# A change to a kernel

A Trainium2 kernel in raw Bass. Each change is traced through the code before it is run; then its result is given, and at the end why.

## The inputs

From the reference program:

~~~python
kernel_name = 'mk_gnn_resnorm_d1_gnn_r8_f1b6d4'
~~~

The reference program's inputs, by name, type and shape:

~~~text
x: float32 [6250, 128]
src: int32 [200000]
dst: int32 [200000]
L0_gnn_Wq: float32 [2, 128, 128]
L0_gnn_bq: float32 [2, 128]
L0_gnn_Wk: float32 [2, 128, 128]
L0_gnn_bk: float32 [2, 128]
L0_gnn_Wv: float32 [2, 128, 128]
L0_gnn_bv: float32 [2, 128]
L0_gnn_Wo: float32 [2, 128, 128]
L0_gnn_bo: float32 [2, 128]
L0_gnn_Wpos: float32 [2, 128, 128]
L0_gnn_bpos: float32 [2, 128]
L0_gnn_Wdeg: float32 [2, 1, 128]
L0_gnn_bdeg: float32 [2, 128]
L0_gnn_ln1_g: float32 [2, 128]
L0_gnn_ln1_b: float32 [2, 128]
L0_gnn_ln2_g: float32 [2, 128]
L0_gnn_ln2_b: float32 [2, 128]
L0_gnn_W1: float32 [2, 128, 512]
L0_gnn_b1: float32 [2, 512]
L0_gnn_W2: float32 [2, 512, 128]
L0_gnn_b2: float32 [2, 128]
~~~

## The kernel

This version passes the check below. Parts that the changes do not touch are left out, as marked.

~~~python
# ... lines 1 to 3 stand in the diff
ALU = mybir.AluOpType
ACT = mybir.ActivationFunctionType
AX_X = mybir.AxisListType.X
F32 = mybir.dt.float32
I32 = mybir.dt.int32
BF16 = mybir.dt.bfloat16
U8 = mybir.dt.uint8
P = 128
N, D, H, L, FF, E = 6250, 128, 8, 2, 512, 200000
HD = D // H
NT = -(-N // P)
NP = NT * P
LAST = N - (NT - 1) * P
T = 8
CH = T * P
# ... lines 19 to 24 stand in the diff
NW = (N - 1) // HALF + 1
QROWS = (NW - 1) * HALF + P
MW = D + H
# ... lines 28 to 34 stand in the diff
RING_KV = 3
WORK = 5
CPT = -(-P * E // (N * CH))
LAG = 1
HG = 32
RUN = 8
RUNS = 10
HSTEPS = NC * T // HG
HEAD_START = 8
# ... lines 44 to 51 left out
NB = 6
JB = NT - NB
CA = CPT * JB + LAG
TB = 7
# ... lines 56 to 58 left out
RING_W = 32
AHEAD = 8
HELD_B = 3
ST = 40
# ... lines 63 to 65 left out
START_MAX = EDGE_TILES - ST
# ... lines 67 to 79 left out
UNITS = unit_order()
NU = len(UNITS)
CHUNK_AT = [u for u, (what, _) in enumerate(UNITS) if what == "chunk"]
BLOCK_AT = [u for u, (what, _) in enumerate(UNITS) if what == "block"]
assert all(b - a > 2 for a, b in zip(BLOCK_AT, BLOCK_AT[1:]))
def is_block(u):
# ... lines 86 to 91 stand in the diff
POS = [TILES.index(j) for j in range(NT)]
NODE_EVERY = 8
# ... lines 94 to 129 left out
def at(slots, u):
    return slots[u] if u < len(slots) else []
# ... lines 132 to 144 stand in the diff
FILL_AT = {f: k for k, f in enumerate(FILL_ORDER)}
def node_banks():
# ... lines 147 to 152 left out
def graph_transformer(nc, x, src, dst, Wq, bq, Wk, bk, Wv, bv, Wo, bo, Wpos, bpos, Wdeg, bdeg,
                      ln1_g, ln1_b, ln2_g, ln2_b, W1, b1, W2, b2, out):
    with ExitStack() as ctx:
        def sb(name, shape, dt=F32):
            return ctx.enter_context(nc.sbuf_tensor(name, shape, dt))
        def semaphore(name):
# ... lines 159 to 165 stand in the diff
        arena = sb("arena", [P, ARENA])
# ... lines 167 to 173 stand in the diff
        q_win = sb("q_win", [P, 2, D])
        att = sb("att", [P, 2, T, H])
        att_ok = sb("att_ok", [P, T, H])
# ... lines 177 to 183 left out
        wz_next = sb("wz_next", [P, QKV])
# ... lines 185 to 192 stand in the diff
        any_idx = sb("any_idx", [P, T], I32)
        any_dst = sb("any_dst", [P, T], I32)
        any_rel = sb("any_rel", [P, T])
        any_win = sb("any_win", [P, 2], I32)
        any_base = sb("any_base", [P, 1])
# ... lines 198 to 207 stand in the diff
        one_tile = sb("one_tile", [P, 2 * ST], BF16)
# ... lines 209 to 211 left out
        def part_of(n):
            words[0] += n
            return arena[:, words[0] - n:words[0]]
        acc = part_of(RING_W * MW).rearrange("p (w m) -> p w m", m=MW)
        acc_b = part_of(HELD_B * MW).rearrange("p (w m) -> p w m", m=MW)
# ... lines 217 to 233 left out
        acc_all = accf.rearrange("p (w m) -> p w m", m=MW)
# ... lines 235 to 237 left out
        wz, zeros, win_words, valid, pass_words, n_over = (
            part_of(n) for n in (QKV, D, 2 * NW, NT, NC, NT + 1))
# ... lines 240 to 253 left out
        n_hot_s, n_hot_d = ([n_hot[:, (o + i * w) * HG // 2:(o + (i + 1) * w) * HG // 2].bitcast(BF16).rearrange(
# ... lines 255 to 262 stand in the diff
        msg = [scratch[:, 5 * CH + i * T * MW:5 * CH + (i + 1) * T * MW].rearrange("p (t m) -> p t m", t=T)
               for i in range(2)]
        in_acc = NW * MW // QKV
        def first_qkv(lo, hi):
            mem, first = (accf, 0) if lo < in_acc else (scratch, in_acc)
# ... lines 268 to 276 left out
        deg, dev, sq, one = (deg_w[:, i * NT:(i + 1) * NT] for i in range(4))
        hist = kv_ring[:].rearrange("p a b c -> p (a b c)").bitcast(BF16)
        n_lo, n_hi = P * HG, NT * HG
# ... lines 280 to 285 stand in the diff
        fold_rep = [early[:, i * P:(i + 1) * P] for i in range(4)]
        fold_t = [early[:, (4 + l) * P:(5 + l) * P] for l in range(L)]
        free = WORK * 2 * P
        edge_r = early[0:NS, free:free + SEG]
        plan_r, plan_h = (early[0:NS, free + SEG + i * CH:free + SEG + (i + 1) * CH].bitcast(BF16) for i in range(2))
        place_cols = early[:, free + 2 * SEG:free + 2 * SEG + 3 * P].rearrange("p (i k) -> p i k", i=3)
        tile_firsts = early[0:NS, free + 2 * SEG + 3 * P:free + 2 * SEG + 3 * P + SEG // P]
        block_firsts, tiles_before = (early[0:NS, o:o + NB] for o in range(free + 2 * SEG + 3 * P + SEG // P, free + 2 * SEG + 3 * P + SEG // P + 2 * NB, NB))
        o_less = free + 2 * SEG + 3 * P + SEG // P + 2 * NB
        is_before = early[0:NS, o_less:o_less + NB * SEG // P].rearrange("p (i k) -> p i k", i=NB)
        seg_dst = scratch[0:NS, 0:SEG].bitcast(I32)
        seg_src = scratch[0:NS, SEG:2 * SEG]
        plan_l = scratch[0:NS, 2 * SEG:2 * SEG + CH].bitcast(BF16)
        psum = ctx.enter_context(nc.psum_tensor("psum", [P, 8, 512], F32))
        q_edge = [psum[:, i, :] for i in range(2)]
        edge_sum = psum[:, 2, 0:MW]
        ex = psum[:, 3, 0:T * H].rearrange("p (t h) -> p t h", t=T)
        apart = [psum[:, 4 + i, :] for i in range(2)]
# ... lines 304 to 309 stand in the diff
            return psum[:, 6 + m % 2, :]
        bank_use, bank_order = node_banks()
        weights_in, x_in = semaphore("weights_in"), semaphore("x_in")
        src_any_in, seg_dst_in, seg_src_in = semaphore("src_any_in"), semaphore("seg_dst_in"), semaphore("seg_src_in")
# ... lines 314 to 321 stand in the diff
        x_padded, digits_ready = semaphore("x_padded"), semaphore("digits_ready")
# ... lines 323 to 326 left out
        early_norm, early_t, early_h, early_mm, early_copy = (
            semaphore(f"early_{n}") for n in ("norm", "t", "h", "mm", "copy"))
        pos_turned, pos_copied, w_folded, w_copied = (semaphore(n) for n in ("pos_turned", "pos_copied", "w_folded", "w_copied"))
# ... lines 330 to 336 stand in the diff
        sort_placed, sort_read, sort_dug, sort_out = (
            semaphore(f"sort_{n}") for n in ("placed", "read", "dug", "out"))
# ... lines 339 to 342 left out
        plan_in = [semaphore(f"plan_in{i}") for i in range(ROWS)]
        plan_ones = semaphore("plan_ones")
        q_in = [semaphore(f"q_in{i}") for i in range(2)]
        apart_made, apart_read, spread = semaphore("apart_made"), semaphore("apart_read"), semaphore("spread")
        prod_ready, score_raw, score_mid, score_ready = (
            semaphore(n) for n in ("prod_ready", "score_raw", "score_mid", "score_ready"))
        exp_ready, den_ready, msg_ready = semaphore("exp_ready"), semaphore("den_ready"), semaphore("msg_ready")
        edge_summed, acc_added = semaphore("edge_summed"), semaphore("acc_added")
# ... lines 351 to 355 left out
        own_step, own_score, own_exp, own_msg = (semaphore(f"own_{n}") for n in ("step", "score", "exp", "msg"))
        node_mm = {name: semaphore(f"node_{name}") for name in BANKED.values()}
        den_step, mean_ready, mean_col, res_added = (semaphore(n) for n in ("den_step", "mean_ready", "mean_col", "res_added"))
        stat_step, stat_ready, norm_log, norm_step, norm_ready, norm_row = (
            semaphore(n) for n in ("stat_step", "stat_ready", "norm_log", "norm_step", "norm_ready", "norm_row"))
# ... lines 361 to 393 left out
        def fill(n, what, h):
            l, u = divmod(n, NU)
            return l * len(FILL_ORDER) + FILL_AT[what, u, h]
        def unit(l, u):
            return l * NU + u
        def chunk_unit(m):
# ... lines 400 to 407 stand in the diff
            for to, what in ((n_src, src), (n_dst, dst)):
                e.dma_start(to, what[COUNT_C * CH:EP].rearrange("(p k) -> p k", p=P)).then_inc(counted_in, 16)
            e.dma_start(src_idx[:], src.rearrange("(p k) -> p k", p=P)).then_inc(src_any_in, 16)
            e.dma_start(seg_src.bitcast(I32), src.rearrange("(p k) -> p k", p=NS)).then_inc(seg_src_in, 16)
# ... lines 412 to 446 left out
        def wait_tables(e, l, of):
            if l == 0:
                for queue in range(2):
                    e.wait_ge(tables_out[2 * of + queue], 16 * len([g for g in groups if g[0] % 2 == queue]))
            else:
                for s in range(WORK):
                    e.wait_ge((kv_out, q_out)[of][s], 16 * layer_uses(s))
# ... lines 454 to 461 stand in the diff
            e.wait_ge(sort_out, 16 * (s + 1))
            if m >= 2:
                e.wait_ge(apart_made, fill(block_unit(m - 2), "hot", 1) + 1)
# ... lines 465 to 475 left out
        def load_queries(e, l, u):
            n = unit(l, u)
            what, i = UNITS[u]
# ... lines 479 to 486 stand in the diff
        def sort_sync(e, s, k):
            if k == 0:
                if s >= 1:
                    e.wait_ge(sort_digit, 8 * s)
                first = e.value_load(start_tile[0:1, s:s + 1], min_val=0, max_val=START_MAX)
# ... lines 492 to 530 left out
        def sync_edges(e):
            e.wait_ge(plan_out, 48)
# ... lines 533 to 538 stand in the diff
                wait_tables(e, l, 0)
# ... lines 540 to 588 left out
        def tensor_first(e):
# ... lines 590 to 610 left out
            for i, bank in enumerate(FOLD_BANKS):
                e.matmul(psum[:, bank, 0:QKV], fold_rep[i], w_raw[:, i % L, :], start=True, stop=True).then_inc(wz_sum, 1)
            for l in range(L):
                e.wait_ge(pos_copied, l + 1)
# ... lines 615 to 629 stand in the diff
            for i in range(tile, NT + 1):
# ... lines 631 to 635 left out
        def plan_of(e, n):
            l, u = divmod(n, NU)
            what, i = UNITS[u]
# ... lines 639 to 655 left out
        def gather_rows(e, n, i):
# ... lines 657 to 659 left out
            to = fill_bank(e, fill(n, "rows", i))
            for t in range(2 * i, min(2 * i + 2, TB)):
                mm = e.matmul(to[:, t % 2 * 2 * D:(t % 2 + 1) * 2 * D], hot_source[:, t * P:(t + 1) * P], source_rows[:, t, :],
                              start=True, stop=True)
# ... lines 664 to 678 stand in the diff
            if what == "turn":
                place_by_edge(e, n, h)
            elif what == "hot":
                edge_by_place(e, n, h)
            elif what == "source":
# ... lines 684 to 694 stand in the diff
            for t in ts:
                m = e.matmul(q_edge[f % 2][:, (t - ts[0]) * P:(t - ts[0] + 1) * P], hotT[n % 2][:, t * P:(t + 1) * P],
                             q_win[:, n % 2, :], start=True, stop=True)
# ... lines 698 to 709 stand in the diff
            if h == 1:
                m.then_inc(edge_summed, 1)
        def sort_tensor(e, s, k):
# ... lines 713 to 716 left out
            ps = node_bank(m)
# ... lines 718 to 738 left out
        def node_tensor(e, l, j, k, held):
# ... lines 740 to 743 left out
            ps = node_bank(m)
            row, col, g, qkv, own, tiny = ws(j)
            bank_free(e, m, held)
            i = POS[j]
            done = node_mm[name]
# ... lines 749 to 763 stand in the diff
                e.transpose(ps[:, 0:P], row, ident[:]).then_inc(done, 1)
# ... lines 765 to 828 left out
        def scalar_first(e):
            e.dma_start(seg_dst, dst.rearrange("(p k) -> p k", p=NS)).then_inc(seg_dst_in, 16)
            chunks = dst.rearrange("(a c n) -> a c n", a=1, n=CH)
            e.dma_start(first_i[0:1, :].unsqueeze(2), chunks[:, :, 0:1], allow_slow_non_contiguous=True).then_inc(bounds_in, 16)
# ... lines 833 to 842 stand in the diff
            e.wait_ge(place_turned, 1)
            e.copy(places[:].rearrange("p i k -> p (i k)"), psum[:, 7, 0:3 * P]).then_inc(place_ready, 1)
            e.wait_ge(digits_ready, 2)
            for g in range(4):
                e.wait_ge(seg_turned, g + 1)
# ... lines 848 to 855 stand in the diff
            for l in range(L):
                e.wait_ge(w_folded, l + 1)
                e.copy(w_qkv[:, l, :], psum[:, l, 0:QKV]).then_inc(w_copied, 1)
            e.wait_ge(first_stats, 1)
            e.wait_ge(weights_ready, 2)
            for i in range(NT + 2):
                early_scalar(e, i)
                if i == PLAN_AT:
# ... lines 864 to 878 stand in the diff
            if m >= 1:
                e.wait_ge(msg_ready, block_unit(m - 1) + 1)
            k = fill(n, "rows", i)
            ts = range(2 * i, min(2 * i + 2, TB))
            e.wait_ge(apart_made, k + 1)
            e.copy(kv_block[:, ts[0]:ts[-1] + 1, :].rearrange("p t d -> p (t d)"), apart[k % 2][:, 0:len(ts) * 2 * D]
                   ).then_inc(apart_read, 1)
        def scalar_fill(e, l, what, u, h):
# ... lines 887 to 893 stand in the diff
                    e.wait_ge(edge_summed, n - 1)
                one_hots(e, hot[n % 2].rearrange("p t j -> p (t j)"), n, "hot", h)
            elif what == "source":
# ... lines 897 to 899 left out
        def make_exp(e, l, u):
            n = unit(l, u)
            ts = tiles_of(u)
# ... lines 903 to 923 left out
        def node_scale(e, l, j, i):
# ... lines 925 to 927 left out
            e.activation(tiny[:, 8:9], tiny[:, 7:8], ACT.Ln, bias=small[:, 0:1]).then_inc(norm_log, 1)
# ... lines 929 to 935 stand in the diff
        def node_scalar(e, l, j, k, held):
            row, col, g, qkv, own, tiny = ws(j)
            i = nth(l, j, "")
            def ps(name):
# ... lines 940 to 1048 left out
        def full_cells(e):
# ... lines 1050 to 1052 left out
            e.tensor_reduce(n_over[0:NB, NT:NT + 1], n_over[0:NB, 0:NT], AX_X, ALU.add).then_inc(count_step, 1)
        def plan_chunks(e, step):
            shift = HALF.bit_length() - 1
# ... lines 1056 to 1061 stand in the diff
            step(e.tensor_copy, wide, passes)
            step(e.tensor_scalar, passes, wide, 1.0, None, ALU.add)
# ... lines 1064 to 1067 left out
            late, found = one_row[:, 3, 0:len(turns)], one_row[:, 2, :]
# ... lines 1069 to 1072 left out
            ahead = one_row[:, 1, :].rearrange("p (c two) -> p c two", two=2)
# ... lines 1074 to 1079 left out
            step(e.tensor_copy, found[:, NB + 8:2 * NB + 8], start_tile[:])
            step(e.tensor_tensor, found[:, 8:8 + NB - 1], found[:, NB + 9:2 * NB + 8], found[:, NB + 8:2 * NB + 7], ALU.subtract)
# ... lines 1082 to 1123 stand in the diff
                step(e.tensor_tensor, square.bitcast(I32), value[:], value[:], ALU.mult)
                step(e.tensor_scalar, digit.bitcast(I32), square.bitcast(I32), 255, None, ALU.bitwise_and)
                step(e.tensor_copy, of[4], digit.bitcast(I32))
                step(e.tensor_tensor, digit.bitcast(I32), square.bitcast(I32), digit.bitcast(I32), ALU.subtract)
                if i == 2:
# ... lines 1129 to 1134 stand in the diff
            e.tensor_scalar(src_digits[1], src_idx[:], P.bit_length() - 1, None, ALU.logical_shift_right).then_inc(digits_ready, 1)
            e.wait_ge(digits_ready, 2)
# ... lines 1137 to 1139 left out
        def vector_first(e):
# ... lines 1141 to 1184 left out
            for s in range(HEAD_START, HSTEPS):
                hist_step(e, s)
                if s == HEAD_START:
                    plan_starts(e, step)
# ... lines 1189 to 1196 stand in the diff
            e.wait_ge(deg_got, 1)
# ... lines 1198 to 1252 left out
        def make_messages(e, l, u):
# ... lines 1254 to 1260 left out
            e.tensor_tensor(msg[n % 2][:, 0:ts, 0:D].rearrange("p t (h d) -> p t h d", d=HD),
                            values.rearrange("p t (h d) -> p t h d", d=HD),
                            ex[:, 0:ts].unsqueeze(3).to_broadcast([P, ts, H, HD]), ALU.mult).then_inc(msg_ready, 1)
        def add_sums(e, l, u):
            n = unit(l, u)
# ... lines 1266 to 1279 stand in the diff
            if i % OB:
                e.tensor_tensor(row, row, edge_sum, ALU.add).then_inc(acc_added, 1)
# ... lines 1282 to 1422 left out
        def vector_edges(e):
# ... lines 1424 to 1428 left out
            for l in range(L):
                slots = node_steps(l)
                make_products(e, l, 0)
                for slot in range(slots_of(l)):
# ... lines 1433 to 1442 left out
                    for j, k in at(slots, slot):
                        node_vector(e, l, j, k)
# ... lines 1445 to 1463 stand in the diff
            e.iota(win_rows[:, :, 1], pattern=[[1, NW]], base=0, channel_multiplier=0).then_inc(pool_step, 1)
# ... lines 1465 to 1471 stand in the diff
                            channel_multiplier=-1).then_inc(sort_tables, 1)
# ... lines 1473 to 1482 stand in the diff
                e.wait_ge(msg_ready, chunk_unit(m - RING_KV) + 1)
            for t in range(T):
# ... lines 1485 to 1668 left out
~~~

## The check

Each version is built for the chip and then run in the instruction-level simulator with its race detector on. The run must end, and the outputs must be finite and agree with the reference within bounds. A version can fail by a data race, a semaphore race, a deadlock, NaN or inf, wrong values, a read of memory that it has not written, or a refusal by the build. The simulator fills memory that was never written with NaN and refuses most reads of bytes that still belong to an earlier tile.

## Change 1, to the kernel above

~~~diff
--- before.py
+++ after.py
@@ -1,3 +1,4 @@
+import itertools
 from contextlib import ExitStack
 import concourse.bass as bass
 from concourse import mybir
@@ -19,6 +20,9 @@
 NC = -(-E // CH)
 EP = NC * CH
 HALF = P // 2
+GROUP = 16
+PIECES = HALF // GROUP
+HALF_CH = CH // 2
 SEG = 2 * CH
 NS = EP // SEG
 DIST = 5
@@ -28,7 +32,6 @@
 FC = FF // P
 QKV = 3 * D
 FAR = 1 << 14
-OUTSIDE = 255.0
 ROWS = 4
 LIMIT = 50.0
 EPS = 1e-5
@@ -86,6 +89,8 @@
     return 0 <= u < NU and UNITS[u][0] == "block"
 def tiles_of(u):
     return TB if is_block(u) else T
+def parts_of(u):
+    return 2 if is_block(u) else 1
 def last_unit(j):
     return CHUNK_AT[min(CPT * (j + 1), CA - 1)] if j < JB else BLOCK_AT[(j - JB) * OB + OB - 1]
 TILES = sorted(range(NT), key=lambda j: (last_unit(j), j))
@@ -132,13 +137,14 @@
 def slots_of(l):
     return max(2 * NU + 2, len(node_steps(l)))
 def unit_fills():
-    fills = {-1: [("turn", u, h) for u in range(2) for h in range(2)]}
+    fills = {-1: [("turn", u, h) for u in range(2) for h in range(parts_of(u))]}
     for u in range(NU):
         ahead = [("source", u + 3, h) for h in range(2) if is_block(u + 3)]
-        turn = [[("turn", u + 2, h)] if u + 2 < NU else [] for h in range(2)]
+        turn = [("turn", u + 2, h) for h in range(parts_of(u + 2))] if u + 2 < NU else []
+        hot = [("hot", u, h) for h in range(parts_of(u))]
         rows = [[("rows", u + 2, i)] if is_block(u + 2) else [] for i in range(4)]
-        fills[2 * u] = turn[0] + rows[0] + turn[1] + rows[1] + ahead
-        fills[2 * u + 1] = [("hot", u, 0)] + rows[2] + [("hot", u, 1)] + rows[3]
+        fills[2 * u] = turn[:1] + rows[0] + turn[1:] + rows[1] + ahead
+        fills[2 * u + 1] = hot[:1] + rows[2] + hot[1:] + rows[3]
     return fills
 FILLS = unit_fills()
 FILL_ORDER = [f for u in range(-1, 2 * NU) for f in FILLS[u]]
@@ -159,7 +165,7 @@
             return ctx.enter_context(nc.semaphore(name))
         kv_table = [nc.dram_tensor(f"kv_table{l}", [NP, 2 * D], F32).ap() for l in range(L)]
         q_table = [nc.dram_tensor(f"q_table{l}", [QROWS, D], F32).ap() for l in range(L)]
-        plan_table = nc.dram_tensor("plan_table", [3, EP], BF16).ap()
+        plan_table = nc.dram_tensor("plan_table", [NC, 6, HALF_CH], BF16).ap()
         win_table = nc.dram_tensor("win_table", [NW, 2], I32).ap()
         sorted_table = nc.dram_tensor("sorted_table", [NB, 2 * NT, 3, P], BF16).ap()
         x_all = sb("x_all", [P, NT, D])
@@ -167,7 +173,7 @@
         kv_ring = sb("kv_ring", [P, RING_KV, T, 2 * D])
         scratch = sb("scratch", [P, 5 * CH + 2 * T * MW])
         src_idx = sb("src_idx", [P, NC * T], I32)
-        plan_mem = sb("plan_mem", [P, ROWS, CH], BF16)
+        plan_mem = sb("plan_mem", [P, ROWS, HALF_CH], BF16)
         plan = plan_mem[:]
         places = sb("places", [P, 3, P], BF16)
         place, place_source, place_target = (places[:, i, :] for i in range(3))
@@ -185,8 +191,7 @@
         cols = sb("cols", [P, L, 8 + FC])
         rows = sb("rows", [1, L, 2, D])
         ident = sb("ident", [P, P])
-        down = sb("down", [P, P])
-        up = sb("up", [P, P])
+        fold = sb("fold", [P, HALF])
         ones = sb("ones", [P, P])
         irregular = sb("irregular", [1, 1], I32)
         steps = sb("steps", [1, 1], I32)
@@ -198,10 +203,14 @@
         iota = sb("iota", [P, P])
         part = sb("part", [P, 1])
         part_1 = sb("part_1", [P, 1])
+        part_64 = sb("part_64", [P, 1])
         small = sb("small", [P, 1])
         window = sb("window", [1, NC], I32)
         deg_z = sb("deg_z", [P, NT])
-        window_ring = sb("window_ring", [1, NC], I32)
+        block_ring = sb("block_ring", [1, 2, CA], I32)
+        in_block = sb("in_block", [P, 2, CA])
+        query_rows = sb("query_rows", [1, CA, PIECES], I32)
+        group_rows = sb("group_rows", [1, PIECES])
         start_tile = sb("start_tile", [1, NB], I32)
         iota_rep = sb("iota_rep", [P, P, RUNS], BF16)
         before = sb("before", [P, P], BF16)
@@ -255,8 +264,7 @@
             "p (a v g) -> p a v g", v=w, g=run) for i in range(2)] for o, w, run in ((0, NT, RUN_HI), (2 * NT, NB, RUN)))
         first_i, last_i, base_i = (by_chunk[:, i, :].bitcast(I32) for i in range(3))
         one_row = by_chunk[:, 3:7, :]
-        seg_base = sb("seg_base", [P, 4])
-        place_tmp = sb("place_tmp", [P, 2])
+        place_tmp = sb("place_tmp", [P, 9])
         hot = [scratch[:, i * CH:(i + 1) * CH].rearrange("p (t j) -> p t j", t=T) for i in range(2)]
         hotT = [scratch[:, (2 + i) * CH:(3 + i) * CH] for i in range(2)]
         prod = scratch[:, 4 * CH:5 * CH]
@@ -280,6 +288,8 @@
         hist_lo = [hist[:, i * n_lo:(i + 1) * n_lo].rearrange("p (a v g) -> p a v g", a=HG // RUN, g=RUN) for i in range(2)]
         hist_hi = [hist[:, 2 * n_lo + i * n_hi:2 * n_lo + (i + 1) * n_hi].rearrange("p (a v g) -> p a v g", v=NT, g=RUN_HI)
                    for i in range(2)]
+        group_i, offset = (kv_ring[:].rearrange("p a b c -> p (a b c)")[0:1, o:o + NC] for o in (n_lo + n_hi, n_lo + n_hi + NC))
+        group_i = group_i.bitcast(I32)
         src_digits = [hist[:, 2 * i * NC * T:2 * (i + 1) * NC * T].bitcast(I32) for i in range(2)]
         early = work[:].rearrange("p s n -> p (s n)")
         early_rows, early_cols = ([early[:, (2 * i + k) * P:(2 * i + k + 1) * P] for i in range(WORK)] for k in range(2))
@@ -304,6 +314,7 @@
         cells = psum[0:NB, 5, 0:NT]
         tiles_sum = psum[0:1, 5, NT:NT + NB]
         too_many = psum[0:1, 5, NT + NB:NT + NB + 1]
+        offsets = psum[:, 2, 0:CA]
         counts = psum[:, 6, 0:NT]
         total = psum[:, 7, 0:1]
         def node_bank(m):
@@ -314,8 +325,9 @@
         bounds_in, plan_out = semaphore("bounds_in"), semaphore("plan_out")
         seg_float, seg_turned, idx_ready = semaphore("seg_float"), semaphore("seg_turned"), semaphore("idx_ready")
         place_made, place_turned, place_ready = (semaphore(f"place_{n}") for n in ("made", "turned", "ready"))
-        seg_based = semaphore("seg_based")
-        seg_step, edge_ready, part_cast = semaphore("seg_step"), semaphore("edge_ready"), semaphore("part_cast")
+        edges_placed = semaphore("edges_placed")
+        edge_ready, part_cast = semaphore("edge_ready"), semaphore("part_cast")
+        chunk_based = semaphore("chunk_based")
         zero_out, win_out = semaphore("zero_out"), semaphore("win_out")
         tables_out = [semaphore(f"tables_out{i}") for i in range(4)]
         pool_step, dve_step = semaphore("pool_step"), semaphore("dve_step")
@@ -330,7 +342,7 @@
         deg_ask, deg_got = semaphore("deg_ask"), semaphore("deg_got")
         first_rows, acc_zero = semaphore("first_rows"), semaphore("acc_zero")
         counted_in, count_step, count_hot, count_done = (semaphore(f"count_{n}") for n in ("in", "step", "hot", "done"))
-        tiles_counted, tiles_summed, firsts_read = (semaphore(n) for n in ("tiles_counted", "tiles_summed", "firsts_read"))
+        tiles_counted, plan_summed, firsts_read = (semaphore(n) for n in ("tiles_counted", "plan_summed", "firsts_read"))
         sort_tables, block_ones = semaphore("sort_tables"), semaphore("block_ones")
         sort_in, sort_digit, sort_total, sort_step = (semaphore(f"sort_{n}") for n in ("in", "digit", "total", "step"))
         sort_ranked, sort_picked, sort_value = (semaphore(f"sort_{n}") for n in ("ranked", "picked", "value"))
@@ -400,8 +412,16 @@
             return m // CA * NU + CHUNK_AT[m % CA]
         def block_unit(m):
             return m // UB * NU + BLOCK_AT[m % UB]
+        of_chunk = [not is_block(n % NU) for n in range(L * NU)]
+        adds = [*itertools.accumulate(2 if chunk else 1 for chunk in of_chunk)]
+        q_loads = [sum(2 * PIECES if of_chunk[m] else 1 for m in range(n % 2, n + 1, 2)) for n in range(L * NU)]
         def count_width(s):
             return min(HG, COUNT_K - s * HG)
+        def hot_columns(n, h):
+            if not is_block(n % NU):
+                return 0, HALF_CH
+            ts = part_tiles(n % NU, h)
+            return ts[0] * P, len(ts) * P
         def part_tiles(u, h):
             return range(4 * h, min(4 * h + 4, tiles_of(u)))
         def sync_first(e):
@@ -454,8 +474,8 @@
         def load_plan(e, l, c):
             m = l * CA + c
             if m >= ROWS:
-                e.wait_ge(apart_made, fill(chunk_unit(m - ROWS), "hot", 1) + 1)
-            e.dma_start(plan[0:3, m % ROWS, :], plan_table[:, c * CH:(c + 1) * CH]).then_inc(plan_in[m % ROWS], 16)
+                e.wait_ge(apart_made, fill(chunk_unit(m - ROWS), "hot", 0) + 1)
+            e.dma_start(plan[0:6, m % ROWS, :], plan_table[c]).then_inc(plan_in[m % ROWS], 16)
         def load_block(e, l, b):
             m = l * UB + b
             s, o = divmod(b, OB)
@@ -479,8 +499,11 @@
             if n >= 2:
                 e.wait_ge(spread, 2 * (n - 1))
             if what == "chunk":
-                w = e.value_load(window[0:1, i:i + 1], min_val=0, max_val=NW - 1)
-                e.dma_start(q_win[:, n % 2, :], q_table[l][bass.ds(w * HALF, P), :]).then_inc(q_in[n % 2], 16)
+                for g in range(PIECES):
+                    first = e.value_load(query_rows[0:1, i, g:g + 1], min_val=0, max_val=QROWS - GROUP)
+                    for at in (g * GROUP, HALF + g * GROUP):
+                        e.dma_start(q_win[at:at + GROUP, n % 2, :], q_table[l][bass.ds(first, GROUP), :]
+                                    ).then_inc(q_in[n % 2], 16)
             else:
                 first = (JB + i // OB) * P
                 e.dma_start(q_win[:, n % 2, :], q_table[l][first:first + P, :]).then_inc(q_in[n % 2], 16)
@@ -533,6 +556,7 @@
             e.wait_ge(plan_ones, 2)
             e.wait_ge(block_ones, 2)
             e.wait_ge(zero_out, 16 * L)
+            e.wait_ge(pool_step, 16)
             for l in range(L):
                 for c in range(ROWS):
                     load_plan(e, l, c)
@@ -615,15 +639,18 @@
                 e.matmul(psum[:, l, 0:QKV], fold_t[l], w_raw[:, l, :], start=True, stop=True).then_inc(w_folded, 1)
             e.wait_ge(tiles_counted, 1)
             e.wait_ge(count_step, 6)
-            e.matmul(tiles_sum, ones[0:NS, 0:1], tiles_before, start=True, stop=True).then_inc(tiles_summed, 1)
-            e.matmul(too_many, n_over[0:NB, NT:NT + 1], ones[0:NB, 0:1], start=True, stop=True).then_inc(tiles_summed, 1)
+            e.matmul(tiles_sum, ones[0:NS, 0:1], tiles_before, start=True, stop=True).then_inc(plan_summed, 1)
+            e.matmul(too_many, n_over[0:NB, NT:NT + 1], ones[0:NB, 0:1], start=True, stop=True).then_inc(plan_summed, 1)
             e.wait_ge(w_copied, L)
             e.wait_ge(wz_ready, 4)
-            e.wait_ge(pool_step, 11)
+            e.wait_ge(pool_step, 12)
             e.wait_ge(bias_in, 16)
             tile = 0
             for s in range(HEAD_START, HSTEPS):
                 hist_product(e, s)
+                if s == HEAD_START + 1:
+                    e.wait_ge(chunk_based, 1)
+                    e.matmul(offsets, ones[0:1, :], offset[0:1, 0:CA], start=True, stop=True).then_inc(plan_summed, 1)
                 while tile * EARLY_BY[1] < (s - HEAD_START + 1) * EARLY_BY[0] and tile < NT + 1:
                     early_tensor(e, tile)
                     tile += 1
@@ -664,15 +691,15 @@
             mm.then_inc(apart_made, 1)
         def place_by_edge(e, n, h):
             edges, of = plan_of(e, n)
-            ts = part_tiles(n % NU, h)
+            at, width = hot_columns(n, h)
             to = fill_bank(e, fill(n, "turn", h))
-            e.matmul(to[:, 0:len(ts) * P], of, edges[:, ts[0] * P:(ts[-1] + 1) * P], start=True, stop=True).then_inc(apart_made, 1)
+            e.matmul(to[:, 0:width], of, edges[:, at:at + width], start=True, stop=True).then_inc(apart_made, 1)
         def edge_by_place(e, n, h):
             edges, of = plan_of(e, n)
-            ts = part_tiles(n % NU, h)
+            at, width = hot_columns(n, h)
             to = fill_bank(e, fill(n, "hot", h))
-            for t in ts:
-                m = e.matmul(to[:, (t - ts[0]) * P:(t - ts[0] + 1) * P], edges[:, t * P:(t + 1) * P], of, start=True, stop=True)
+            for t in range(0, width, P):
+                m = e.matmul(to[:, t:t + P], edges[:, at + t:at + t + P], of, start=True, stop=True)
             m.then_inc(apart_made, 1)
         def tensor_fill(e, l, what, u, h):
             n = unit(l, u)
@@ -684,11 +711,40 @@
                 source_by_edge(e, n, h)
             else:
                 gather_rows(e, n, h)
+        def spread_chunk(e, l, u):
+            n = unit(l, u)
+            e.wait_ge(apart_read, fill(n, "turn", 0) + 1)
+            e.wait_ge(q_in[n % 2], 16 * q_loads[n])
+            if n >= 1:
+                e.wait_ge(prod_ready, 2 * n)
+            for t in range(T // 2):
+                for h in range(2):
+                    m = e.matmul(q_edge[h][:, t * P:(t + 1) * P], hotT[n % 2][h * HALF:(h + 1) * HALF, t * P:(t + 1) * P],
+                                 q_win[h * HALF:(h + 1) * HALF, n % 2, :], start=True, stop=True)
+                    if t == T // 2 - 1:
+                        m.then_inc(spread, 1)
+        def sum_chunk(e, l, u):
+            n = unit(l, u)
+            e.wait_ge(apart_read, fill(n, "hot", 0) + 1)
+            e.wait_ge(den_ready, n + 1)
+            e.wait_ge(msg_ready, n + 1)
+            if n >= 1:
+                e.wait_ge(acc_added, adds[n - 1])
+            by_edge = hot[n % 2].rearrange("p t j -> p (t j)")
+            for t in range(T // 2):
+                for h in range(2):
+                    m = e.matmul(edge_sum[h * HALF:(h + 1) * HALF], by_edge[:, t * P + h * HALF:t * P + (h + 1) * HALF],
+                                 msg[n % 2][:, h * T // 2 + t, :], start=t == 0, stop=t == T // 2 - 1)
+            m.then_inc(edge_summed, 1)
         def spread_queries(e, l, u, h):
             n = unit(l, u)
             f = 2 * n + h
+            if not is_block(u):
+                if h == 0:
+                    spread_chunk(e, l, u)
+                return
             e.wait_ge(apart_read, fill(n, "turn", h) + 1)
-            e.wait_ge(q_in[n % 2], 16 * (n // 2 + 1))
+            e.wait_ge(q_in[n % 2], 16 * q_loads[n])
             if f >= 2:
                 e.wait_ge(prod_ready, f - 1)
             ts = part_tiles(u, h)
@@ -698,12 +754,16 @@
             m.then_inc(spread, 1)
         def sum_edges(e, l, u, h):
             n = unit(l, u)
+            if not is_block(u):
+                if h == 0:
+                    sum_chunk(e, l, u)
+                return
             if h == 0:
                 e.wait_ge(apart_read, fill(n, "hot", 1) + 1)
                 e.wait_ge(den_ready, n + 1)
                 e.wait_ge(msg_ready, n + 1)
                 if n >= 1:
-                    e.wait_ge(acc_added, n)
+                    e.wait_ge(acc_added, adds[n - 1])
             last = tiles_of(u) - 1
             for t in part_tiles(u, h):
                 m = e.matmul(edge_sum, hot[n % 2][:, t, :], msg[n % 2][:, t, :], start=t == 0, stop=t == last)
@@ -749,15 +809,20 @@
             if name == "sums":
                 e.wait_ge(own_msg, nth(l, j, ""))
                 if held:
-                    e.wait_ge(acc_added, unit(l, last_unit(j)) + 1)
+                    e.wait_ge(acc_added, adds[unit(l, last_unit(j))])
                 e.matmul(ps[:, 0:MW], ident[:], own, start=True, stop=False)
+                lower, upper = ps[0:HALF, 0:MW], ps[HALF:P, 0:MW]
                 if held and j >= JB:
-                    parts = [(ident, acc_b[:, (j - JB) % HELD_B, :])]
+                    mm = e.matmul(ps[:, 0:MW], ident[:], acc_b[:, (j - JB) % HELD_B, :], start=False, stop=True)
+                elif held:
+                    e.matmul(lower, fold[:], acc[:, 2 * j % RING_W, :], start=False, stop=False)
+                    mm = e.matmul(upper, fold[:], acc[:, (2 * j + 1) % RING_W, :], start=False, stop=True)
                 else:
-                    near = [(shift, w) for shift, w in ((ident, 2 * j), (down, 2 * j - 1), (up, 2 * j + 1)) if 0 <= w < NW]
-                    parts = [(shift, acc[:, w % RING_W, :] if held else acc_all[:, w, :]) for shift, w in near]
-                for shift, what in parts:
-                    mm = e.matmul(ps[:, 0:MW], shift[:], what, start=False, stop=what is parts[-1][1])
+                    if j > 0:
+                        e.matmul(lower, ident[:, HALF:P], acc_all[:, 2 * j - 1, :], start=False, stop=False)
+                    if 2 * j + 1 < NW:
+                        e.matmul(upper, ident[:, 0:HALF], acc_all[:, 2 * j + 1, :], start=False, stop=False)
+                    mm = e.matmul(ps[:, 0:MW], ident[:], acc_all[:, 2 * j, :], start=False, stop=True)
                 mm.then_inc(done, 1)
             elif name == "sums_t":
                 e.wait_ge(mean_ready, nth(l, j, ""))
@@ -833,10 +898,10 @@
             e.dma_start(last_i[0:1, 0:NC - 1].unsqueeze(2), chunks[:, 0:NC - 1, CH - 1:CH],
                         allow_slow_non_contiguous=True).then_inc(bounds_in, 16)
             e.dma_start(last_i[0:1, NC - 1:NC], dst[E - 1:E].rearrange("(a b) -> a b", a=1)).then_inc(bounds_in, 16)
-            e.wait_ge(pool_step, 7)
+            e.wait_ge(pool_step, 8)
             for l in range(L):
                 e.dma_start(q_table[l][NP:QROWS, :], zero_rows).then_inc(zero_out, 16)
-            e.wait_ge(pool_step, 9)
+            e.wait_ge(pool_step, 10)
             e.dma_start(win_table.rearrange("(a w) b -> a w b", a=1), win_rows).then_inc(win_out, 16)
             e.wait_ge(seg_src_in, 16)
             e.copy(seg_src, seg_src.bitcast(I32)).then_inc(seg_float, 1)
@@ -848,8 +913,7 @@
                 e.copy(src_idx[:].rearrange("p (q k) -> p k q", k=2 * T)[:, 4 * g:4 * g + 4, :],
                        psum[:, (0, 1, 3, 4)[g], 0:4 * NS].rearrange("p (t q) -> p t q", t=4)).then_inc(idx_ready, 1)
             e.wait_ge(edge_ready, 1)
-            e.copy(plan_r, edge_r).then_inc(part_cast, 1)
-            e.copy(seg_dst, seg_dst.bitcast(F32)).then_inc(part_cast, 1)
+            e.copy(plan_r, edge_r.bitcast(I32)).then_inc(part_cast, 1)
             for l in range(L):
                 e.wait_ge(pos_turned, l + 1)
                 e.copy(fold_t[l], psum[:, l, 0:P]).then_inc(pos_copied, 1)
@@ -864,15 +928,16 @@
                     e.wait_ge(edge_ready, 3)
                     e.copy(plan_l, seg_dst).then_inc(part_cast, 1)
                     e.copy(plan_h, edge_r.bitcast(I32)).then_inc(part_cast, 1)
-                    e.wait_ge(part_cast, 4)
+                    e.wait_ge(part_cast, 3)
+                    to = plan_table.rearrange("(q i) (k h) n -> k q i h n", i=2, h=2)
                     for k, part_of in enumerate((plan_h, plan_l, plan_r)):
-                        e.dma_start(plan_table[k].rearrange("(p k) -> p k", p=NS), part_of).then_inc(plan_out, 16)
+                        e.dma_start(to[k], part_of.rearrange("q (i h n) -> q i h n", i=2, h=2)).then_inc(plan_out, 16)
             first_tables(e, 1)
         def one_hots(e, to, n, what, h):
             k = fill(n, what, h)
-            width = len(part_tiles(n % NU, h)) * P
+            at, width = (512 * h, len(part_tiles(n % NU, h)) * P) if what == "source" else hot_columns(n, h)
             e.wait_ge(apart_made, k + 1)
-            e.activation(to[:, 512 * h:512 * h + width], apart[k % 2][:, 0:width], ACT.Relu, bias=1.0, scale=-1.0
+            e.activation(to[:, at:at + width], apart[k % 2][:, 0:width], ACT.Relu, bias=1.0, scale=-1.0
                          ).then_inc(apart_read, 1)
         def copy_rows(e, n, i):
             m = n // NU * UB + UNITS[n % NU][1]
@@ -887,7 +952,7 @@
             n = unit(l, u)
             if what == "turn":
                 if n >= 2:
-                    e.wait_ge(spread, 2 * (n - 2) + h + 1)
+                    e.wait_ge(spread, 2 * (n - 1))
                 one_hots(e, hotT[n % 2], n, "turn", h)
             elif what == "hot":
                 if n >= 2:
@@ -929,7 +994,7 @@
             e.wait_ge(norm_log, n)
             e.activation(tiny[:, 9:10], tiny[:, 8:9], ACT.Exp, scale=-0.5).then_inc(norm_ready, 1)
         def clear_spans(j):
-            lo, hi = max(2 * j - 1, 0), 2 * j + 1 if j < JB - 1 else (CA - 1) // 2 + AHEAD + 1
+            lo, hi = 2 * j, 2 * j + 2 if j < JB - 1 else (CA - 1) // 2 + AHEAD + 2
             at_lo, at_hi = lo % RING_W, (hi - 1) % RING_W + 1
             return [(at_lo, at_hi)] if at_lo < at_hi else [(at_lo, RING_W), (0, at_hi)]
         cleared_by = [sum(len(clear_spans(i)) for i in range(j)) for j in range(JB + 1)]
@@ -1056,6 +1121,8 @@
             e.wait_ge(bounds_in, 48)
             step(e.tensor_scalar, window[:], first_i, shift, None, ALU.logical_shift_right)
             step(e.tensor_scalar, base_i, window[:], shift, None, ALU.logical_shift_left)
+            step(e.tensor_scalar, group_i, first_i, -GROUP, None, ALU.bitwise_and)
+            e.tensor_tensor(offset, group_i, base_i, ALU.subtract).then_inc(chunk_based, 1)
             step(e.tensor_tensor, passes, last_i, base_i, ALU.subtract)
             step(e.tensor_scalar, passes, passes, P.bit_length() - 1, None, ALU.logical_shift_right)
             wide = one_row[:, 0, :]
@@ -1082,42 +1149,50 @@
             step(e.tensor_scalar, found[:, 8:8 + NB - 1], found[:, 8:8 + NB - 1], ST - 0.5, None, ALU.is_gt)
             step(e.tensor_reduce, found[:, 5:6], found[:, 8:8 + NB - 1], AX_X, ALU.add)
             step(e.tensor_scalar, found[:, 6:7], found[:, 2 * NB + 7:2 * NB + 8], E / P - ST, None, ALU.is_lt)
-            step(e.tensor_scalar, found[:, 0:1], found[:, 0:1], -float(NC), None, ALU.add)
+            step(e.tensor_tensor, last_i, last_i, group_i, ALU.subtract)
+            step(e.tensor_scalar, last_i, last_i, shift, None, ALU.logical_shift_right)
+            step(e.tensor_scalar, one_row[:, 1, 0:CA], last_i[:, 0:CA], 0.5, None, ALU.is_gt)
+            step(e.tensor_reduce, found[:, 0:1], one_row[:, 1, 0:CA], AX_X, ALU.add)
             step(e.tensor_copy, found[:, 2:3], n_over[0:1, 0:1])
             step(e.tensor_reduce, found[:, 7:8], found[:, 0:7], AX_X, ALU.add)
-            step(e.tensor_scalar, window_ring[:], window[:], RING_W - 1, None, ALU.bitwise_and)
+            step(e.tensor_scalar, block_ring[:, 0, :], window[:, 0:CA], RING_W - 1, None, ALU.bitwise_and)
+            step(e.tensor_scalar, block_ring[:, 1, :], window[:, 0:CA], 1.0, None, ALU.add)
+            step(e.tensor_scalar, block_ring[:, 1, :], block_ring[:, 1, :], RING_W - 1, None, ALU.bitwise_and)
             e.tensor_scalar(irregular[:], found[:, 7:8], 1.0, None, ALU.min).then_inc(plan_ready, 1)
+        def plan_offsets(e, step):
+            e.wait_ge(plan_summed, 3)
+            step(e.tensor_scalar, in_block[:, 0, :], offsets, part_64[:], None, ALU.is_le)
+            step(e.tensor_scalar, in_block[:, 1, :], offsets, part_64[:], None, ALU.is_gt)
         def plan_bases(e, step):
-            shift = HALF.bit_length() - 1
-            first = seg_base[0:NS, 0:2].bitcast(I32)
             e.wait_ge(seg_dst_in, 16)
-            step(e.tensor_scalar, first, seg_dst[:, ::CH], shift, None, ALU.logical_shift_right)
-            step(e.tensor_scalar, first, first, shift, None, ALU.logical_shift_left)
             step(e.tensor_copy, tile_firsts, seg_dst[:, ::P])
             step(e.tensor_scalar, block_firsts, iota[0:NS, 0:NB], float(P), float(P * JB), ALU.mult, ALU.add)
             step(e.tensor_tensor, is_before, tile_firsts.unsqueeze(1).to_broadcast([NS, NB, SEG // P]),
                  block_firsts.unsqueeze(2).to_broadcast([NS, NB, SEG // P]), ALU.is_lt)
             e.tensor_reduce(tiles_before, is_before, AX_X, ALU.add).then_inc(tiles_counted, 1)
-            e.wait_ge(tiles_counted, 1)
-            e.tensor_copy(seg_base[0:NS, 2:4], first).then_inc(seg_based, 1)
+            e.tensor_scalar(edge_r.bitcast(I32), seg_dst, HALF - 1, None, ALU.bitwise_and).then_inc(edges_placed, 1)
         def plan_starts(e, step):
-            e.wait_ge(tiles_summed, 2)
+            e.wait_ge(plan_summed, 2)
             step(e.tensor_scalar, block_firsts[0:1], tiles_sum, -1.0, 0.0, ALU.add, ALU.max)
             e.tensor_scalar(start_tile[:], block_firsts[0:1], float(START_MAX), None, ALU.min).then_inc(firsts_read, 1)
-            e.wait_ge(tiles_summed, 2)
+            e.wait_ge(plan_summed, 2)
             e.tensor_copy(n_over[0:1, 0:1], too_many).then_inc(firsts_read, 1)
             e.wait_ge(firsts_read, 2)
         def plan_digits(e):
             e.wait_ge(edge_ready, 1)
-            e.wait_ge(part_cast, 2)
+            e.wait_ge(part_cast, 1)
             e.tensor_scalar(edge_r.bitcast(I32), seg_dst, 8, None, ALU.logical_shift_right).then_inc(edge_ready, 1)
             e.wait_ge(edge_ready, 2)
             e.tensor_scalar(seg_dst, seg_dst, 255, None, ALU.bitwise_and).then_inc(edge_ready, 1)
         def plan_places(e, step):
-            square, digit = (place_tmp[:, i:i + 1] for i in range(2))
+            square, digit, is_upper, is_lower = (place_tmp[:, i:i + 1] for i in range(4))
+            coefs = place_tmp[:, 4:4 + DIST]
             step(e.memset, place_cols, 0.0)
-            for i, (value, rows) in enumerate(((part, (0, 1, 2, 3, 4)), (part_1, (0, 1, 2, 6, 7)), (part_1, (3, 4, 5, 6, 7)))):
-                of = [place_cols[:, i, r:r + 1] for r in rows]
+            step(e.tensor_scalar, is_upper, part[:], HALF - 0.5, None, ALU.is_gt)
+            step(e.tensor_scalar, is_lower, is_upper, -1.0, 1.0, ALU.mult, ALU.add)
+            step(e.scalar_tensor_tensor, out=part_64[:], in0=is_upper, scalar=-float(HALF), in1=part[:], op0=ALU.mult, op1=ALU.add)
+            for i, (value, rows) in enumerate(((part_64, (0, 1, 2, 3, 4)), (part_1, (0, 1, 2, 6, 7)), (part_1, (3, 4, 5, 6, 7)))):
+                of = [coefs[:, r:r + 1] if i == 0 else place_cols[:, i, r:r + 1] for r in rows]
                 step(e.tensor_scalar, of[0], ones[:, 0:1], 256.0, None, ALU.mult)
                 step(e.tensor_scalar, of[1], ones[:, 0:1], 1.0, None, ALU.mult)
                 step(e.tensor_scalar, of[2], value[:], -2.0, None, ALU.mult)
@@ -1129,6 +1204,9 @@
                     e.tensor_copy(of[3], digit.bitcast(I32)).then_inc(place_made, 1)
                 else:
                     step(e.tensor_copy, of[3], digit.bitcast(I32))
+                if i == 0:
+                    for h, where in enumerate((is_lower, is_upper)):
+                        step(e.tensor_scalar, place_cols[:, 0, h:2 * DIST:2], coefs, where, None, ALU.mult)
         def source_digits(e):
             e.wait_ge(src_any_in, 16)
             e.tensor_scalar(src_digits[0], src_idx[:], P - 1, None, ALU.bitwise_and).then_inc(digits_ready, 1)
@@ -1189,8 +1267,9 @@
                     plan_chunks(e, step)
                 if s == HEAD_START + 4:
                     plan_digits(e)
+                    plan_offsets(e, step)
             e.wait_ge(hist_sum, HSTEPS)
-            e.wait_ge(pool_step, 10)
+            e.wait_ge(pool_step, 11)
             e.wait_ge(early_norm, NT)
             step(e.scalar_tensor_tensor, out=deg, in0=counts, scalar=1.0, in1=valid, op0=ALU.add, op1=ALU.mult)
             e.tensor_reduce(one[:, 0:1], deg, AX_X, ALU.add).then_inc(deg_ask, 1)
@@ -1266,14 +1345,16 @@
             what, i = UNITS[u]
             e.wait_ge(edge_summed, n + 1)
             if n >= 1:
-                e.wait_ge(acc_added, n)
+                e.wait_ge(acc_added, adds[n - 1])
             if what == "chunk":
-                done = cleared_by[JB] * l + cleared_by[min(max((i // 2 + AHEAD - RING_W + 1) // 2 + 1, 0), JB)]
+                done = cleared_by[JB] * l + cleared_by[min(max((i // 2 + AHEAD + 1 - RING_W) // 2 + 1, 0), JB)]
                 if done:
                     e.wait_ge(acc_cleared, done)
-                w = e.value_load(window_ring[0:1, i:i + 1], min_val=0, max_val=RING_W - 1)
-                row = acc[:, bass.ds(w, 1), :].rearrange("p a m -> p (a m)")
-                e.tensor_tensor(row, row, edge_sum, ALU.add).then_inc(acc_added, 1)
+                for k in range(2):
+                    w = e.value_load(block_ring[0:1, k, i:i + 1], min_val=0, max_val=RING_W - 1)
+                    row = acc[:, bass.ds(w, 1), :].rearrange("p a m -> p (a m)")
+                    e.scalar_tensor_tensor(out=row, in0=edge_sum, scalar=in_block[:, k, i:i + 1], in1=row, op0=ALU.mult,
+                                           op1=ALU.add).then_inc(acc_added, 1)
                 return
             g = l * NB + i // OB
             row = acc_b[:, (i // OB) % HELD_B, :]
@@ -1445,19 +1526,32 @@
                     for s, k in at(SORTS, slot) if l == 0 else []:
                         sort_vector(e, s, k)
         def plan_edges(e):
-            e.wait_ge(seg_based, 1)
-            for h in range(2):
-                e.tensor_scalar(edge_r[:, h * CH:(h + 1) * CH], seg_dst[:, h * CH:(h + 1) * CH],
-                                seg_base[0:NS, 2 + h:3 + h], OUTSIDE, ALU.subtract, ALU.min).then_inc(seg_step, 1)
-            e.wait_ge(seg_step, 2)
-            e.tensor_tensor(seg_dst.bitcast(F32), edge_r, edge_r, ALU.mult).then_inc(edge_ready, 1)
+            e.wait_ge(edges_placed, 1)
+            e.tensor_tensor(seg_dst, edge_r.bitcast(I32), edge_r.bitcast(I32), ALU.mult).then_inc(edge_ready, 1)
+        def plan_queries(e):
+            wide = [1, CA, PIECES]
+            rows = query_rows[:].bitcast(F32)
+            each = group_rows[:].unsqueeze(1).to_broadcast(wide)
+            e.wait_ge(chunk_based, 1)
+            e.tensor_tensor(rows, each, offset[:, 0:CA].unsqueeze(2).to_broadcast(wide), ALU.subtract).then_inc(pool_step, 1)
+            e.wait_ge(pool_step, 13)
+            e.tensor_scalar(rows, rows, 0.0, float(HALF), ALU.is_lt, ALU.mult).then_inc(pool_step, 1)
+            e.wait_ge(pool_step, 14)
+            e.tensor_tensor(rows, rows, each, ALU.add).then_inc(pool_step, 1)
+            e.wait_ge(pool_step, 15)
+            e.tensor_tensor(query_rows[:], rows, base_i[:, 0:CA].unsqueeze(2).to_broadcast(wide), ALU.add
+                            ).then_inc(pool_step, 1)
         def pool_first(e):
             e.iota(iota_i, pattern=[[1, P]], base=0, channel_multiplier=0).then_inc(pool_step, 1)
             e.memset(ones[:], 1.0).then_inc(pool_step, 1)
             e.wait_ge(pool_step, 2)
-            for to, off in ((ident, 0), (down, -HALF), (up, HALF)):
-                e.affine_select(out=to[:], in_=ones[:], pattern=[[1, P]], compare_op=ALU.is_equal, fill=0.0, base=-off,
-                                channel_multiplier=-1).then_inc(pool_step, 1)
+            e.affine_select(out=ident[:], in_=ones[:], pattern=[[1, P]], compare_op=ALU.is_equal, fill=0.0, base=0,
+                            channel_multiplier=-1).then_inc(pool_step, 1)
+            e.wait_ge(pool_step, 3)
+            e.tensor_tensor(fold[:], ident[:, 0:HALF], ident[:, HALF:P], ALU.add).then_inc(pool_step, 1)
+            e.iota(query_rows[:, 0, :], pattern=[[GROUP, PIECES]], base=0, channel_multiplier=0).then_inc(pool_step, 1)
+            e.wait_ge(pool_step, 5)
+            e.tensor_copy(group_rows[:], query_rows[:, 0, :]).then_inc(pool_step, 1)
             e.memset(small[:, 0:1], EPS).then_inc(pool_step, 1)
             e.memset(zero_rows, 0.0).then_inc(pool_step, 1)
             e.iota(win_rows[:, :, 0], pattern=[[HALF, NW]], base=0, channel_multiplier=0).then_inc(pool_step, 1)
@@ -1465,7 +1559,7 @@
             e.affine_select(out=valid, in_=ones[:, 0:NT], pattern=[[-P, NT]], compare_op=ALU.is_ge, fill=0.0, base=N - 1,
                             channel_multiplier=-1).then_inc(pool_step, 1)
             e.memset(ones_b[:], 1.0).then_inc(pool_step, 1)
-            e.wait_ge(pool_step, 11)
+            e.wait_ge(pool_step, 12)
             e.affine_select(out=before[:], in_=ones_b[:], pattern=[[1, P]], compare_op=ALU.is_gt, fill=0.0, base=0,
                             channel_multiplier=-1).then_inc(sort_tables, 1)
             e.affine_select(out=earlier[:], in_=ones_b[:, 0:ST], pattern=[[1, ST]], compare_op=ALU.is_gt, fill=0.0, base=0,
@@ -1473,10 +1567,11 @@
             e.affine_select(out=one_tile[:], in_=ones_b[:, 0:2 * ST], pattern=[[1, 2 * ST]], compare_op=ALU.is_equal, fill=0.0,
                             base=-(ST - 1), channel_multiplier=0).then_inc(sort_tables, 1)
             plan_edges(e)
+            plan_queries(e)
             e.wait_ge(deg_ask, 1)
             e.memset(plan, 0.0).then_inc(plan_ones, 1)
             e.wait_ge(plan_ones, 1)
-            e.memset(plan[0:DIST], 1.0).then_inc(plan_ones, 1)
+            e.memset(plan[0:2 * DIST], 1.0).then_inc(plan_ones, 1)
         def gather(e, l, c):
             m = l * CA + c
             if m >= RING_KV:
~~~

### Trace

1. Hunks in order.
- Constants: GROUP=16, PIECES=4, HALF_CH=512; OUTSIDE goes.
- `unit_fills`: one turn and one hot fill per chunk, two per block.
- `plan_table` [196,6,512]; `plan_mem` columns halved; `down`/`up` replaced by `fold`; new `part_64`, `block_ring`, `in_block`, `query_rows`, `group_rows`; `place_tmp` [P,9].
- `group_i`, `offset` in `kv_ring`; `offsets` in PSUM bank 2.
- Semaphores `edges_placed`, `chunk_based`, `plan_summed`; lists `adds`, `q_loads`.
- `load_plan`, `load_queries`, `spread_chunk`, `sum_chunk`, the "sums" node matmuls.
- Scalar casts and plan store, `clear_spans`, `plan_chunks`, `plan_offsets`, `plan_places`, `add_sums`, Pool start and `plan_queries`.

2. Sizes. N=6250 gives NT=49, JB=43, NC=196, CPT=4, CA=173, NW=98, QROWS=6336. SBUF: removed 1024 (`down`, `up`), 4096 (`plan_mem`), 784 (`window_ring`); added 256, 1384, 1384, 2768 and some tens of bytes. Net growth is about nil.

3. Plan rows. `"(q i) (k h) n -> k q i h n"` puts digit k of half h in row 2k+h. `place_cols[:, 0, h:2*DIST:2]` takes columns h, h+2 .. h+8, five, equal to the five `coefs`. Rows 6 to 9 must be ones, and `e.memset(plan[0:2 * DIST], 1.0)` sets 0 to 9 before `load_plan` fills 0 to 5. For place p, d = 256·hi + lo - 2·r·(p mod 64) + (p mod 64)², with r = dst & 63. Lower places see half 0, upper places half 1. Every value is exact in bf16.

4. Does dropping the clamp at 255 let padding edges match a place? The padded edges begin at 200000, in chunk 195. The chunk path ends at chunk 172, edge 177151. No padding is reached. Chunk 172 may hold nodes from 5504 up; they land in blocks 86 and above, which no tile below JB reads.

5. Offsets. For first=40: base=0, group 32, offset 32. `in_block` 0 holds places 32..63 (block w), `in_block` 1 holds places 0..31 (block w+1). `query_rows`: 64, 80, 32, 48, matching those places. The extreme is 6208+64+48=6320, equal to QROWS-GROUP. The span test `(last - group) >> 6` over CA chunks feeds `found[:, 0:1]`, so a wider chunk goes to `irregular`. An average chunk spans 32 nodes.

6. Spread. `hotT[h*64:(h+1)*64]` times `q_win[h*64:(h+1)*64]` goes to `q_edge[h]`. Do two row tiles meet in one bank? h=0 writes bank 0 and h=1 bank 1, so the row-tile rule that the Trainium skill's PSUM page gives is kept. Reuse is held by `prod_ready, 2 * n`. Column t of half h is tile 4h+t, and `msg[..., h * T // 2 + t]` agrees.

7. Sum. Outputs 0:64 and 64:128 of bank 2 interleave, each with start at t=0. The same page says the clear reaches only the written quadrants, so the second start leaves the first group's bits alone. The single increment is on the last matmul, and matmuls complete in program order.

8. Query loads. Eight DMAs of 16 partitions share `q_in[n % 2]`. Could a later unit's increments meet the wait early? Load n first waits `spread, 2 * (n - 1)`, which follows unit n-2's full count, so only one unit is outstanding per semaphore. `q_loads` adds 8 per chunk and 1 per block on the same parity. The local name `at` hides the helper only inside `load_queries`, all of which is printed.

9. `acc_added`. Chunks increment twice: adds = 2, 4, ... and +1 for a block. PE waits `adds[n - 1]`, DVE likewise, node sums `adds[unit(l, last_unit(j))]`. The two rows w and w+1 mod 32 differ. `scalar_tensor_tensor` has one PSUM tensor, one SBUF tensor and a [P,1] scalar, which is legal.

10. Ring. Tile j clears blocks 2j, 2j+1. Chunk i writes at most i//2+9. For i=60: (30+9-32)//2+1=4, tiles 0..3, which free slots up to 7; block 39 is slot 7. For i=172: block 95, (95-32)//2+1=32 tiles. The last clear runs 84 to 95, slots 20..31, one span. The counts agree, and tile 31 is summed after chunk 128, so the wait can be met.

11. Node sums. `fold` adds partitions m and m+64: lower from block 2j, upper from 2j+1. The unheld branch uses `ident[:, HALF:P]` for the window below and `ident[:, 0:HALF]` for the one above, the old shifts. In the held branch the lower half never sees stop=True. Does that matter? The skill states that `last_mm` has no observable effect, and the start over all partitions sets every bit; whether a builder check objects is not stated. This leaves some doubt.

12. Pool counts: ident 3, fold 4, iota 5, copy 6, EPS 7, zero rows 8, windows 9 and 10, valid 11, `ones_b` 12, then `plan_queries` 13..16. Printed waits moved 7→8, 9→10, 10→11, 11→12, and sync waits 16. Same-engine reads follow waits 3, 5, 13, 14, 15. Waits on `pool_step` in omitted lines cannot be checked.

13. Deadlock at start. Is `chunk_based` available? DVE raises it inside `s == HEAD_START`, after `plan_starts`, which needs `plan_summed` 2, issued by PE before its loop. PE waits for it after `hist_product(9)`, whose hot step follows on DVE. Pool's `plan_edges` precedes `plan_queries`, so `edge_ready` 1 does not depend on it. No cycle.

14. Memory of `offset`. Hist uses words 0..5663 of `kv_ring`; `group_i` and `offset` use 5664..6055 of 6144. PE's read is closed by `plan_summed, 3` on DVE before `deg_ask`; Pool's read is closed by its own wait for `pool_step` 13. As far as the print names it, bank 2 is otherwise `edge_sum`, whose first matmul follows messages from DVE. Whether an omitted early matmul uses bank 2, or omitted code reuses `base_i`, is not printed.

15. Edge digits. DVE writes `edge_r`, Pool squares into `seg_dst` after `edges_placed`, Scalar casts `plan_r` after `edge_ready` 1, DVE overwrites `edge_r` only after `part_cast` 1; casts then total 3, matching `part_cast, 3`. The removed `tiles_counted` wait guarded only the removed copy. `-GROUP` as an integer mask keeps the high bits if encoded as int32.

16. Scalar turn now waits `spread, 2 * (n - 1)` even for h=0. A chunk's two increments come together; for a block u the old code demanded the same count for h=1 in the same slot. PE's slot order is omitted, yet `make_products(e, l, 0)` before the loop points to spreads running a unit ahead.

17. Weighing. No printed line yields a fault. The riskiest new access is the second accumulator row, block w+1, closed by the `AHEAD + 1 - RING_W` wait and the two-block clear. Residual risks are the half without stop, bank 2's hidden users and omitted `pool_step` waits. The forecast is a pass.

Verdict before the run: it passes the check (chance of passing: 77 in 100).

### Result

The version was refused by the build.

~~~text
AssertionError: tensor_tensor on nc.gpsimd: an integer add needs in0, in1 and out of one dtype, got dt.float32, dt.int32 and dt.int32 (neuron-cc: NCC_EBIR028 "Integer TensorTensor operation add requires matching dtypes for all operands"); convert first, or use nc.vector.tensor_tensor
  line 1745, in graph_transformer: block.gpsimd(program(pool_first, pool_edges, pool_general))
  line 1729, in run: first(e)
  line 1570, in pool_first: plan_queries(e)
  line 1542, in plan_queries: e.tensor_tensor(query_rows[:], rows, base_i[:, 0:CA].unsqueeze(2).to_broadcast(wide), ALU.add
~~~

## Trying a fix

The message refuses the last instruction of `plan_queries`, a Pool `tensor_tensor` with `ALU.add`. Its in0 is `rows`, the F32 view of `query_rows`; its in1 is `base_i`, bitcast to I32; its output `query_rows[:]` is I32. That is exactly float32, int32, int32. The change added this line and relied on an implicit cast inside the add, which Pool's integer add does not allow. The rows hold small whole numbers as floats, so a repair can convert them before the add. A Pool copy from `rows` to `query_rows[:]` does so in place without new storage, and then all three operands are I32. The copy takes `pool_step` 16, the add becomes 17, and the sync wait must follow. The other printed Pool `tensor_tensor` calls, in `fold`, `plan_edges` and earlier in `plan_queries`, use one dtype each.

~~~diff
--- before.py
+++ after.py
@@ -557,5 +557,5 @@
             e.wait_ge(block_ones, 2)
             e.wait_ge(zero_out, 16 * L)
-            e.wait_ge(pool_step, 16)
+            e.wait_ge(pool_step, 17)
             for l in range(L):
                 for c in range(ROWS):
@@ -1540,5 +1540,7 @@
             e.tensor_tensor(rows, rows, each, ALU.add).then_inc(pool_step, 1)
             e.wait_ge(pool_step, 15)
-            e.tensor_tensor(query_rows[:], rows, base_i[:, 0:CA].unsqueeze(2).to_broadcast(wide), ALU.add
+            e.tensor_copy(query_rows[:], rows).then_inc(pool_step, 1)
+            e.wait_ge(pool_step, 16)
+            e.tensor_tensor(query_rows[:], query_rows[:], base_i[:, 0:CA].unsqueeze(2).to_broadcast(wide), ALU.add
                             ).then_inc(pool_step, 1)
         def pool_first(e):
~~~

The copy turns values such as 64, 80, 32 and 48 into exact integers, and the add then has one dtype throughout. The wait for 16 orders the add after the copy, and the sync queue's wait for 17 covers the finished rows. No memory is added. The remaining risk is a fault that the refusal hid: the half of the node sums without a stop, the negative integer mask, or an omitted user of bank 2 or `base_i`. A pass is more likely than not. Chance of passing: 77 in 100.

The patched version stopped with an error in the simulator.

~~~text
RuntimeError: Attempt to read from psum tensor psum but that data is in the middle of an accumulation group. 
~~~

### A second try, on top of the first

The build now accepts the kernel, so the first fault is gone and the run shows one that it hid. The message refuses a read of `psum` inside an open accumulation group. It names no line, but the printed code has one group that fits. In the held branch of the node "sums", `ident` times `own` opens all 128 partitions with `stop=False`. `fold` into `upper` then closes partitions 64 to 127, while `fold` into `lower` has `stop=False` and is the last matmul there. This is the half that step 11 doubted. The change split one closing matmul into two halves and gave only one a stop. `lower` needs its own. `sum_chunk` stops both halves at its last t, and the `j >= JB` and unheld branches close with a full matmul, so they need nothing.

~~~diff
--- before.py
+++ after.py
@@ -816,5 +816,5 @@
                     mm = e.matmul(ps[:, 0:MW], ident[:], acc_b[:, (j - JB) % HELD_B, :], start=False, stop=True)
                 elif held:
-                    e.matmul(lower, fold[:], acc[:, 2 * j % RING_W, :], start=False, stop=False)
+                    e.matmul(lower, fold[:], acc[:, 2 * j % RING_W, :], start=False, stop=True)
                     mm = e.matmul(upper, fold[:], acc[:, (2 * j + 1) % RING_W, :], start=False, stop=True)
                 else:
~~~

Each half now ends with its own stop, so all 128 partitions are closed when the sums are read. The stop changes no value, and the increment stays on `upper`, which completes last. The new risk is small: a stop on part of a group was already used for `upper`. What weighs more is that the message names no bank, so the read may lie elsewhere, and later reads and the numerical comparison have not been reached. Chance of passing: 80 in 100.

The patched version passed the check.

The run confirms both edits together: the patched version passed in the simulator and was not run on a chip. The patch cures both faults for the check and keeps every part of the change. It gives up a little: one more Pool instruction and wait, which the sync queue's wait now covers too. The second try's reading that the open group was the `lower` half is borne out. No other printed place needs the same mend.

## Why change 1 failed

The rule that decides the refusal stands in the build's message: a Pool integer add takes operands of one dtype. The Trainium skill's GPSIMD page describes the exact integer add for inputs and output all of one 32-bit integer dtype. Before the change no such add existed: `load_queries` read `window` and scaled the value by `HALF` itself.

The second fault has another rule: the simulator refuses a PSUM read while data that it covers is in an accumulation group that no matmul with `stop=True` has ended. Before the change, the last entry of `near` was a matmul over all partitions and carried the stop, so both halves were closed. By the measurement that step 11 cites, the stop has no observable effect on hardware, so that edit marks the end of the group for the check and leaves the sums as they were.

On a chip. The build refuses this version, so no program exists and nothing reaches a chip.

The trace in hindsight. Step 12 missed the first fault. Its counts are right, but it walked `plan_queries` only for semaphore counts ("`plan_queries` 13..16") and never set down the operand dtypes. Step 5 worked out the row values without asking in which dtype each operand held them. The declaration of `query_rows` and the two `bitcast` calls were the cue. Step 17 is therefore false where it says that no printed line yields a fault, and its forecast of a pass was wrong.

Step 11 saw the second fault: the lower half in the held branch never gets `stop=True`. It left open whether a checker objects. The second run answers that: the simulator refused the read, and the patched version passed with the stop added. Step 17 counted this only as a residual risk.

Step 15 also has a gap: its claim on `-GROUP` rests on an "if" about encoding that it did not settle. The pass shows that the line does not fail the check.

Two side remarks are false, though neither hides a fault. Step 5 gives 6208+64+48=6320 as the extreme row. A group start gets the extra 64 only where it is below `offset`, and `offset` is at most 48, so 48 never gets it. In the last window the nodes end at 6249, so `offset` is at most 32 and the largest first row is 6208+64+16=6288. The value 6320 is only a bound. Step 8 says that the local name `at` hides the helper only inside `load_queries`. The change also binds `at` in `place_by_edge`, `edge_by_place` and `one_hots`, and none of these calls the helper.

To carry over. When a change adds a `tensor_tensor` add on Pool with an int32 output, write out the dtype of in0, in1 and out after every `bitcast`; if they are not all the same integer dtype, expect the build to refuse it. When a change splits the last matmul of a group by partitions, give each part its own stop.
